# A change to a kernel

A Trainium2 kernel in raw Bass. Each change is traced through the code before it is run; then its result is given, and at the end why.

## The inputs

From the reference program:

~~~python
kernel_name = 'mk_recurrent_d1_jaxref_r8_96dd47'
~~~

The reference program's inputs, by name, type and shape:

~~~text
L0_attn_x: float32 [4, 256, 256]
L0_attn_ln1_w: float32 [256]
L0_attn_in_proj_w: float32 [4256, 256]
L0_attn_conv_w: float32 [2176, 1, 4]
L0_attn_conv_b: float32 [2176]
L0_attn_A_log: float32 [32]
L0_attn_D_param: float32 [32]
L0_attn_dt_bias: float32 [32]
L0_attn_mnorm_w: float32 [2048]
L0_attn_out_proj_w: float32 [256, 2048]
L0_attn_ln2_w: float32 [256]
L0_attn_mlp_in_w: float32 [2048, 256]
L0_attn_mlp_out_w: float32 [256, 1024]
L0_ffn_gate_w: float32 [8, 256]
L0_ffn_shared_wg: float32 [352, 256]
L0_ffn_shared_wu: float32 [352, 256]
L0_ffn_shared_wd: float32 [256, 352]
L0_ffn_exp_wg: float32 [8, 176, 256]
L0_ffn_exp_wu: float32 [8, 176, 256]
L0_ffn_exp_wd: float32 [8, 256, 176]
~~~

## The kernel

This version passes the check below. Parts that the changes do not touch are left out, as marked.

~~~python
from contextlib import ExitStack
import concourse.bass as bass
from concourse import mybir
from concourse.alu_op_type import AluOpType as ALU
ACT = mybir.ActivationFunctionType
F32 = mybir.dt.float32
F32R = mybir.dt.float32r
BF16 = mybir.dt.bfloat16
U32 = mybir.dt.uint32
AX_X = mybir.AxisListType.X
P = 128
BATCH, SEQ, HID = 4, 256, 256
TOK = BATCH * SEQ
TT = TOK // P
KH = HID // P
HEADS, HD, NST, TAPS = 32, 64, 64, 4
DIN = HEADS * HD
XCH = DIN + 2 * NST
CT = DIN // P
PAIRS = CT // 2
# ... lines 21 to 25 left out
FFP = FT * P
ROUTED_SCALE = 2.5
EPS = 1e-5
SPLIT = 3
NR = NE + 1
# ... lines 31 to 38 stand in the diff
RAW_PLACE = (0, 1, 2, 3) + (0, 2, 3, 1) * 2
SLOT = KH * (XCH - 1536)
SETUP = [(("xr", 0), 6), (("xr", 1), 3), (("xr", 2), 4), (("xr", 3), 5), (("dt", 0), 6), (("dt", 1), 3),
         (("dtt", 0), 7)]
ROUTE_STEP, COMB_STEP = 6, 8
XN_AT = {3: (0, 1), 5: (2, 3)}
ORDER = (0, 1, 2, 3, PAIRS, 4, 5, 6, 7)
def place(unit):
    return ORDER.index(unit)
def units_at(i, last):
    if i < 2:
        return [PAIRS - 2 + i]
    if last or i >= PAIRS:
        return []
    return ([PAIRS] if i == PAIRS - 2 else []) + [i - 2]
def convolved_at(i, last):
    return [PAIRS - 3] if i == 0 else units_at(i - 1, last)
def in_step(i, lag, prev):
# ... lines 57 to 63 stand in the diff
        if i < PAIRS:
            keys += [("xtr", i), ("z", i)]
# ... lines 66 to 72 stand in the diff
        if last and i == ROUTE_STEP:
            keys += [("gate", 0), ("gate", 1)]
        if last and i == ROUTE_STEP + 1:
            keys.append(("prob", 0))
        if last and i == COMB_STEP:
            keys += [("comb", 0), ("comb", 1)]
# ... lines 79 to 89 stand in the diff
MLP_ITEMS = MOE_ITEMS[:4]
EARLY = (("gate", 0), ("gate", 1), ("up", 0))
class Banks:
    def __init__(self):
        self.base = [0] * 8
    def phase(self, items, times=1, carried=None):
        base, seen, table = list(self.base), [0] * 8, {}
        for key, bank in items:
            table[key] = (bank, base[bank], seen[bank])
            seen[bank] += 1
        self.base = [b + times * n for b, n in zip(self.base, seen)]
        if carried is not None:
            key, bank = carried
            table[key] = (bank, base[bank], -1)
        return {k: (bank, b0, seen[bank], n) for k, (bank, b0, n) in table.items()}
# ... lines 105 to 112 stand in the diff
IN_LAST = BANKS.phase(sequence_items(True, True), 1, CARRIED)
IN_MOE = BANKS.phase(MOE_ITEMS, FT)
IN_MOE_ACC = BANKS.phase([(("acc", n), ACC + n) for n in range(4)])
IN_X1T = BANKS.phase([(("x1t", n), n) for n in range(4)])
IN_MLP = BANKS.phase(MLP_ITEMS, MT)
IN_MLP_ACC = BANKS.phase([(("acc", n), ACC + n) for n in range(4)])
def fills(table, key, it=0):
    bank, base, per, n = table[key]
    return bank, it * per + (base + n)
# ... lines 122 to 135 stand in the diff
A_LN = A_EXP + 1
# ... lines 137 to 142 stand in the diff
R_COMB = 2 + 2 * TT + 4 + 7
R_PART = R_COMB + 1
R_SPLIT = R_PART + 1
RA_HI, RA_MID = 1, 3
def build(nc, x, wx, wz, wo, wgu, wd, pack_a_in, pack_b_in, eye_in, sel_head_in, sel_exp_in, out):
    with ExitStack() as ctx:
        def sb(name, shape, dt=F32):
            return ctx.enter_context(nc.sbuf_tensor(name, shape, dt))
        def sem(name):
            return ctx.enter_context(nc.semaphore(name))
        wx_r = sb("wx_r", [P, 2, KH * XCH], F32R)
        wz_r = sb("wz_r", [P, 2, KH * DIN], F32R)
        wo_r = sb("wo_r", [P, 2, CT * HID], F32R)
        xrT = sb("xrT", [P, 2, KH, TOK], F32R)
        g_r = sb("g_r", [P, 2, 2, 512], F32R)
        wdt_r = sb("wdt_r", [P, 2, KH, P], F32R)
# ... lines 159 to 169 left out
        pack_a = sb("pack_a", [P, sum(n for _, n in PACK_A)])
        pack_b = sb("pack_b", [P, sum(n for _, n in PACK_B)])
# ... lines 172 to 176 left out
                col += n
        ident, ln1_sb, cb = small["ident"], small["ln1"], small["conv_b"]
        cw = small["conv_w"].rearrange("p (j s) -> p j s", s=TAPS)
        wdt_sb = small["wdt"].rearrange("p (k n) -> p k n", k=KH)
        wgate_sb = small["wgate"].rearrange("p (k n) -> p k n", k=KH)
# ... lines 182 to 188 stand in the diff
        st = sb("st", [P, 6, TT])
        xn_all = sb("xn_all", [P, TT, HID])
# ... lines 191 to 197 stand in the diff
        xsT_v = xsT[:, :].rearrange("p (j t) -> p j t", j=CT)
        bT = sb("bT", [NST, SEQ])
        cT = sb("cT", [NST, SEQ])
        acc = sb("acc", [P, 2, 2, SEQ])
        acc_bc = sb("acc_bc", [P, 1, SEQ])
        gsq = sb("gsq", [P, 512])
        s_sb = sb("s_sb", [P, SEQ + P])
        var_g = sb("var_g", [P, 2])
        rstd_g = sb("rstd_g", [P, 2])
# ... lines 207 to 217 stand in the diff
        hraw = arena[:, 6144:7168].rearrange("p (r n) -> p r n", r=2)
        sg = arena[:, 7168:8192].rearrange("p (r n) -> p r n", r=2)
        ssq_x1 = sb("ssq_x1", [P, TT])
        var_x1 = sb("var_x1", [P, TT])
        rstd_x1 = sb("rstd_x1", [P, TT])
        raw = [arena[:, SLOT * n:SLOT * n + SLOT] for n in range(4)]
        v, q_, neg, e, u, lnu, d, c_, f, dtT, dec, part = (
            arena[:, 4 * SLOT + SEQ * n:4 * SLOT + SEQ * (n + 1)] for n in range(12))
# ... lines 226 to 230 left out
        junk = xsT[:, 0:2048].rearrange("p (t n) -> p t n", t=TT)
        wgate_all = wgate_sb.unsqueeze(2).to_broadcast([P, KH, P // NE, NE])
        _, score, top, mask0, mask1, wsc, topf = (rk[:, 64 * n:64 * n + 64].rearrange("p (t e) -> p t e", t=TT)
                                                     for n in range(7))
        topi = rk[:, 448:512].bitcast(U32).rearrange("p (t e) -> p t e", t=TT)
# ... lines 236 to 255 left out
        v_step, a_step, p_step = sem("v_step"), sem("a_step"), sem("p_step")
# ... lines 257 to 267 left out
        def await_full(eng, table, key, it=0):
# ... lines 269 to 271 left out
        def await_free(eng, table, key, it=0):
            b, n = fills(table, key, it)
            if not (isinstance(n, int) and n == 0):
                eng.wait_ge(bank_free[b], n)
            return bank[b]
        def await_read(eng, table, key, it=0):
            b, n = fills(table, key, it)
            eng.wait_ge(bank_free[b], n + 1)
        def is_full(ins, table, key):
            ins.then_inc(bank_full[table[key][0]], 1)
        def is_free(ins, table, key):
            ins.then_inc(bank_free[table[key][0]], 1)
        def reached(eng, name, n):
            eng.wait_ge(S[name], n + CREDIT)
# ... lines 286 to 308 left out
        def at(b, n, size):
            return slice(b * n, b * n + size) if isinstance(b, int) else bass.ds(b * n, size)
# ... lines 311 to 315 left out
        def _(sp):
            sp.dma_start(xn_all[:, 0:2, :], x[:, 0:2, :]).then_inc(loaded_x[0], 16)
# ... lines 318 to 325 left out
            sp.dma_start(xn_all[:, 2:TT, :], x[:, 2:TT, :]).then_inc(loaded_x[1], 16)
# ... lines 327 to 331 left out
            for dst, src in ((pack_b, pack_b_in), (eye, eye_in), (sel_head, sel_head_in)):
                sp.dma_start(dst[:], src).then_inc(loaded_small[1], 16)
# ... lines 334 to 340 left out
            for q in range(BATCH):
                if q < 2:
                    reached(sp, "xs_ready", BATCH * UNITS)
                else:
                    await_read(sp, IN_LAST, ("xn", q - 2))
                sp.dma_start(acc[:, q % 2, :, :], x[:, 2 * q:2 * q + 2, :]).then_inc(loaded_xq[q % 2], 16)
            def weights(m, r):
                reached(sp, "gu_split", m - 1)
                sp.dma_start(raw_gu[:, r, :], wgu[at(m, P, P), :]).then_inc(loaded_gu[r], 16)
                reached(sp, "d_split", m - 1)
                sp.dma_start(raw_d[:, r, :], wd[at(m, P, P), :]).then_inc(loaded_d[r], 16)
# ... lines 352 to 358 left out
            await_read(sp, IN_LAST, ("op", 0))
# ... lines 360 to 378 left out
        def split_chunk(eng, n):
# ... lines 380 to 382 left out
            if w == 1:
                dst, hi = (wz_v[:, s, :, 512 * c:512 * c + 512] for s in (1, 0))
                src = src.rearrange("p (k n) -> p k n", k=KH)
            else:
                dst, hi = (wo_r[:, s, 1024 * c:1024 * c + 1024] for s in (1, 0))
            eng.tensor_tensor(dst, src, hi.bitcast(F32), ALU.subtract).then_inc(S["wzo_split"], 1)
        @block.vector
        def _(dve):
            steps = [0]
            def step(ins):
                steps[0] += 1
                ins.then_inc(v_step, 1)
                dve.wait_ge(v_step, steps[0])
            def many(made):
                for ins in made:
                    steps[0] += 1
                    ins.then_inc(v_step, 1)
                dve.wait_ge(v_step, steps[0])
# ... lines 401 to 405 left out
            step(dve.memset(comb_split[:], 0.0))
            def centre(g):
                a, b = LN_GROUPS[g]
                dve.wait_ge(loaded_x[g], 16)
                step(dve.reduce_sum(st[:, 0, a:b], xn_all[:, a:b, :], AX_X))
                step(dve.tensor_scalar(st[:, 1, a:b], st[:, 0, a:b], 1.0 / HID, None, ALU.mult))
                many([dve.tensor_scalar(xn_all[:, t, :], xn_all[:, t, :], st[:, 1, t:t + 1], None, ALU.subtract)
                      for t in range(a, b)])
                assert steps[0] == V_CENTRED[g], steps
            def norm_xr(g):
                a, b = LN_GROUPS[g]
                dve.wait_ge(p_step, P_RSTD * (g + 1))
# ... lines 418 to 426 stand in the diff
                for k in range(KH):
                    toks = slice(SEQ * q, SEQ * q + SEQ)
                    ins = dve.scalar_tensor_tensor(xrT[:, 1, k, toks], pb[:, 256 * k:256 * k + 256], ln1_sb[:, k:k + 1],
                                                   xrT[:, 0, k, toks].bitcast(F32), ALU.mult, ALU.subtract)
                is_free(ins, IN_SETUP, ("xr", q))
            def convolve(unit, table, it, turn, name="xp"):
                key = (name, unit)
                pb = await_full(dve, table, key, it)
                n = place(unit)
                reached(dve, "tap_ready", turn * UNITS + n + 1)
                n_tiles = 2 if unit < PAIRS else 1
                at0 = turn * CONV + n * 4 - (2 if n > place(PAIRS) else 0)
                for s in range(1, TAPS):
                    for jj in range(n_tiles):
                        if s > 1:
                            reached(dve, "conv_step", at0 + (s - 2) * n_tiles + jj + 1)
                        a = conv_place(unit)[:, jj, s:SEQ]
                        ins = dve.scalar_tensor_tensor(a, pb[:, jj * SEQ:jj * SEQ + SEQ - s],
                                                       cw[:, 2 * unit + jj, TAPS - 1 - s:TAPS - s], a, ALU.mult, ALU.add)
                        if s < TAPS - 1:
                            ins.then_inc(S["conv_step"], 1)
                is_free(ins, table, key)
            centre(0)
            centre(1)
# ... lines 451 to 457 stand in the diff
            convolve(ORDER[1], IN_FIRST, 0, 0)
            norm_xr(1)
            convolve(ORDER[2], IN_FIRST, 0, 0)
            for q in range(1, BATCH):
                split_xr(q)
# ... lines 463 to 469 stand in the diff
                rows = slice(HEADS * b, HEADS * b + HEADS)
                made.append(dve.tensor_scalar(v[rows, :], pb[rows, (b % 2) * SEQ:(b % 2) * SEQ + SEQ], dt_bias[rows, :], None,
                                              ALU.add))
            many(made)
            for n in range(2):
# ... lines 475 to 481 stand in the diff
            many([dve.tensor_scalar(d, u, -1.0, None, ALU.add), dve.tensor_scalar(f, e, -1.0, 1.0, ALU.mult, ALU.add),
                  dve.tensor_scalar(q_, v, 0.0, None, ALU.max)])
            step(dve.tensor_tensor(c_, e, d, ALU.subtract))
            step(dve.tensor_tensor(c_, c_, f, ALU.mult))
            dve.wait_ge(a_step, A_LN)
            step(dve.tensor_tensor(c_, c_, lnu, ALU.add))
            step(dve.tensor_tensor(dtT, q_, c_, ALU.add))
            assert steps[0] == V_DT
            convolve(ORDER[4], IN_FIRST, 0, 0)
            dve.wait_ge(a_step, A_DEC)
            step(dve.memset(dec[:, 0:1], 0.0))
            assert steps[0] == V_RESET
            dve.wait_ge(a_step, A_HI)
            step(dve.tensor_tensor(part, dec, hi, ALU.subtract))
            assert steps[0] == V_PART
            def by_head(s, whole):
                return [dve.tensor_copy(decay0[HEADS * s:HEADS * s + HEADS, SEQ * b:SEQ * b + SEQ],
                                        whole[HEADS * b:HEADS * b + HEADS, :]) for b in range(BATCH)]
            many(by_head(0, hi))
# ... lines 501 to 511 stand in the diff
                for ins in made:
                    r_steps[0] += 1
                    ins.then_inc(r_step, 1)
                dve.wait_ge(r_step, r_steps[0])
            def variance(key, table, it):
                pb = await_full(dve, table, key, it)
                ins = dve.tensor_scalar(var_g[:], pb[:, 0:2], 1.0 / DIN, EPS, ALU.mult, ALU.add)
                is_free(ins, table, key)
# ... lines 520 to 525 stand in the diff
                                                   ALU.mult, ALU.add)
# ... lines 527 to 548 stand in the diff
                    if last:
                        for q in XN_AT.get(i, ()):
                            dve.wait_ge(loaded_xq[q % 2], 16 * (q // 2 + 1))
                            for t in range(2):
                                tt = 2 * q + t
                                ins = dve.tensor_scalar(acc[:, q % 2, t, :], acc[:, q % 2, t, :], st[:, 1, tt:tt + 1],
                                                        st[:, 4, tt:tt + 1], ALU.subtract, ALU.mult)
                            ins.then_inc(S["xq_normed"], 1)
                    if i == 3 and prev:
                        residual(("op", -1), b - 1, table, it)
                    h = in_step(i, 1, prev)
# ... lines 560 to 617 left out
            def hidden(base, count, table, routed):
                for m, r, first, last in tiles(dve, count):
                    for u in range(2):
# ... lines 621 to 627 left out
                        await_read(dve, table, ("gate", u), m)
# ... lines 629 to 631 left out
                        dst = hraw[:, u, :]
                        ins = dve.tensor_tensor(dst, sg[:, u, :], pb[:, :], ALU.mult)
                        is_free(ins, table, ("up", u))
                        if routed:
                            pc = await_full(dve, table, ("comb", u), m)
                            await_read(dve, table, ("up", u), m)
                            ins = dve.tensor_tensor(dst, dst, pc[:, :], ALU.mult)
                            is_free(ins, table, ("comb", u))
                    if routed and isinstance(m, int) and m == 1:
                        reached(dve, "ssq_ready", 1)
                        dve.tensor_scalar(var_x1[:], ssq_x1[:], 1.0 / HID, EPS, ALU.mult, ALU.add).then_inc(S["var1_ready"], 1)
# ... lines 643 to 659 left out
            for n in range(4):
# ... lines 661 to 667 left out
                dst = xx[:, 2 * n:2 * n + 2, :]
                dve.tensor_tensor(dst, dst, prod, ALU.add).then_inc(S["out_ready"], 1)
        @block.scalar
        def _(act):
# ... lines 672 to 674 left out
            def squares(g):
                act.wait_ge(v_step, V_CENTRED[g])
                for t in range(*LN_GROUPS[g]):
                    ins = act.activation(junk[:, t, :], xn_all[:, t, :], ACT.Square, accum_out=st[:, 2, t:t + 1])
                    ins.then_inc(a_step, 1)
            def hi_xr(q):
                pb = await_full(act, IN_SETUP, ("xr", q))
                for k in range(KH):
                    ins = act.activation(xrT[:, 0, k, SEQ * q:SEQ * q + SEQ], pb[:, 256 * k:256 * k + 256], ACT.Copy,
                                         scale=ln1_sb[:, k:k + 1])
                ins.then_inc(S["xr_hi"], 1)
            def hi_chunk(n):
                w, c = divmod(n, NCH)
                act.wait_ge(loaded_raw[RAW_PLACE[n]], 16 * (n // 4 + 1))
                if w == 0:
                    a, size = WX_CHUNKS[c]
                    ins = act.activation(wx_v[:, 0, :, a:a + size], raw[c][:, 0:KH * size].rearrange("p (k n) -> p k n", k=KH),
                                         ACT.Copy)
                elif w == 1:
                    ins = act.activation(wz_v[:, 0, :, 512 * c:512 * c + 512],
                                         raw[RAW_PLACE[n]][:, 0:1024].rearrange("p (k n) -> p k n", k=KH), ACT.Copy)
                else:
                    reached(act, "wo_scaled", c + 1)
                    ins = act.activation(wo_r[:, 0, 1024 * c:1024 * c + 1024], raw[RAW_PLACE[n]][:, 0:1024], ACT.Copy)
                ins.then_inc(S["chunk_hi"], 1)
            def first_tap(unit, table, it, turn, name="xp"):
                pb = await_full(act, table, (name, unit), it)
                if unit == PAIRS:
                    gone = place(PAIRS) + 1 - UNITS
                else:
                    gone = place(unit - 2) + 1 if unit > 1 else unit - 1
                if not (isinstance(turn, int) and turn == 0 and gone <= 0):
                    reached(act, "xs_ready", turn * UNITS + gone)
                for jj in range(2 if unit < PAIRS else 1):
                    ins = act.activation(conv_place(unit)[:, jj, :], pb[:, jj * SEQ:jj * SEQ + SEQ], ACT.Identity,
                                         bias=cb[:, 2 * unit + jj:2 * unit + jj + 1],
                                         scale=cw[:, 2 * unit + jj, TAPS - 1:TAPS])
                ins.then_inc(S["tap_ready"], 1)
            def silu_conv(unit, table, it, name="xp"):
                await_read(act, table, (name, unit), it)
# ... lines 715 to 727 left out
            first_tap(ORDER[0], IN_FIRST, 0, 0)
            hi_chunk(3)
            first_tap(ORDER[1], IN_FIRST, 0, 0)
            hi_chunk(4)
            hi_chunk(5)
            act.wait_ge(a_step, A_SQUARES[1])
            silu_conv(ORDER[0], IN_FIRST, 0)
            first_tap(ORDER[2], IN_FIRST, 0, 0)
            act.wait_ge(loaded_small[1], SMALL[1])
            act.activation(wdt_r[:, 0], wdt_sb, ACT.Copy).then_inc(S["small_hi"], 1)
            for q in range(1, BATCH):
                hi_xr(q)
            hi_chunk(6)
            silu_conv(ORDER[1], IN_FIRST, 0)
            first_tap(ORDER[3], IN_FIRST, 0, 0)
            hi_chunk(7)
            silu_conv(ORDER[2], IN_FIRST, 0)
            first_tap(ORDER[4], IN_FIRST, 0, 0)
# ... lines 746 to 757 stand in the diff
            act.wait_ge(v_step, V_RESET)
            act.activation(hi, dec, ACT.Copy).then_inc(a_step, 1)
            pb = await_full(act, IN_SETUP, ("dtt", 0))
            is_free(act.activation(dt_tok[:, :, :].rearrange("p c n -> p (c n)"), pb[:, 0:2 * P], ACT.Copy), IN_SETUP,
# ... lines 762 to 769 stand in the diff
            def hi_gu(m, r):
                act.wait_ge(loaded_gu[r], (m - r) * 8 + 16)
                act.activation(wgu_r[:, r, 0].rearrange("p k g n -> p (k g n)"), raw_gu[:, r, :], ACT.Copy)\
                   .then_inc(S["gu_hi"], 1)
            def hi_d(m, r):
                act.wait_ge(loaded_d[r], (m - r) * 8 + 16)
# ... lines 776 to 786 stand in the diff
                        if i == 0:
                            reached(act, "xdt_ready", b * PAIRS)
                            act.activation(dt_seq[:], dt_tok[:, :, at(b, HEADS, HEADS)], ACT.Copy).then_inc(S["dt_ready"], 1)
                            reached(act, "dt_ready", b + 1)
                        for c in range(2):
                            for n in range(4):
                                cols = slice(HD * n, HD * n + HD)
                                ins = act.activation(xdt[:, i % 2, c, cols], pb[:, c * 256 + HD * n:c * 256 + HD * n + HD],
                                                     ACT.Copy, scale=dt_seq[:, c, 4 * i + n:4 * i + n + 1])
# ... lines 796 to 804 left out
                    if i == 0:
# ... lines 806 to 808 left out
                        ins = act.activation(s_sb[:], pb[:, 0:SEQ + P], ACT.Copy)
                        is_free(ins, table, ("s", 0))
                    for q in XN_AT.get(i, ()) if last else ():
                        pb = await_full(act, table, ("xn", q), it)
                        ins = act.activation(xnT[:, 0, :, SEQ * q:SEQ * q + SEQ], pb[:, :].rearrange("p (k t) -> p k t", k=KH),
                                             ACT.Copy)
                        ins.then_inc(S["xn_hi"], 1)
                    if last and i == 3:
                        act.activation(wgate_r[:, 0].rearrange("p k (c e) -> p k c e", e=NE), wgate_all, ACT.Copy)\
                           .then_inc(S["small_hi"], 1)
                    if last and i == ROUTE_STEP:
                        for n in range(2):
# ... lines 821 to 826 stand in the diff
                        if h == 0:
                            if prev:
                                await_full(act, table, ("ssq", -1), it)
                            dst = gsq[:, :]
                        else:
                            if h != 1 or prev:
                                reached(act, "gsq_ready", sums(b, h - 2 if h != 1 else -1))
                            dst = sq[:, h % 2, :]
                        act.activation(dst, y_sb[:, h % 2, :], ACT.Square).then_inc(S["sq_ready"], 1)
                        reached(act, "op_done", b * PAIRS + h - 1)
                        act.activation(g_r[:, 0, h % 2, :], y_sb[:, h % 2, :], ACT.Copy).then_inc(S["g_hi"], 1)
                    for unit in convolved_at(i, last):
                        own = i < 3
                        if unit < PAIRS and (prev or not own):
                            await_read(act, table, ("y", -1 if own else unit), it)
                        silu_conv(unit, table, it, "xp" if i > 0 else "carried")
                    if last and i == COMB_STEP:
# ... lines 844 to 847 left out
                        await_read(act, table, ("comb", 0), it)
                        await_read(act, table, ("comb", 1), it)
                        act.activation(comb_split[0:NR, :], combT[0:NR, :], ACT.Copy).then_inc(ra_step, 1)
                    if last and i == COMB_STEP + 1:
                        act.wait_ge(r_step, R_PART)
                        act.activation(cmid[0:NR, 0:TOK], cpart[0:NR, :], ACT.Copy).then_inc(ra_step, 1)
                        act.wait_ge(ra_step, RA_HI + 1)
                        act.activation(comb_split[32:32 + NR, :], cmid[0:NR, 0:TOK], ACT.Copy).then_inc(ra_step, 1)
            def hidden(base, count, table, routed):
                made = ("comb" if routed else "up")
                for m, r, first, last in tiles(act, count):
# ... lines 859 to 873 left out
                    if routed and isinstance(m, int) and m == 1:
                        await_read(act, IN_LAST, ("op", 0))
# ... lines 876 to 885 left out
            def high_half(table, made, m, u, r, n):
                await_read(act, table, (made, u), m)
                reached(act, "down_done", n - 4)
                act.activation(hid[:, r, 0, u * HALF:u * HALF + HALF], hraw[:, u, :], ACT.Copy).then_inc(S["h_hi"], 1)
            hidden(0, FT, IN_MOE, True)
            for q in range(4):
                pb = await_full(act, IN_X1T, ("x1t", q))
                for k in range(KH):
                    ins = act.activation(x1T[:, 0, k, SEQ * q:SEQ * q + SEQ], pb[:, 256 * k:256 * k + 256], ACT.Copy,
                                         scale=ln2_sb[:, k:k + 1])
# ... lines 896 to 898 left out
        def _(pool):
# ... lines 900 to 903 left out
            def step(ins):
                steps[0] += 1
                ins.then_inc(p_step, 1)
                pool.wait_ge(p_step, steps[0])
            for g, (a, b) in enumerate(LN_GROUPS):
                pool.wait_ge(a_step, A_SQUARES[g])
# ... lines 910 to 940 left out
            await_read(pool, IN_SETUP, ("dtt", 0))
# ... lines 942 to 945 left out
            def root(key, table, it):
                await_read(pool, table, key, it)
                pool.tensor_tensor(rstd_g[:], var_g[:], power[:, 0:2], ALU.pow).then_inc(S["rstd_ready"], 1)
            for b, table, it, prev, last in sequences(pool):
                for i in steps_of(last):
# ... lines 951 to 962 stand in the diff
                    if i == 2 and prev:
                        root(("ssq", -1), table, it)
                    h = in_step(i, 2, prev)
                    if h is not None:
# ... lines 967 to 969 left out
                    h = in_step(i, 1, prev)
                    if h is not None:
                        await_read(pool, table, ("y", h), it)
                        if h >= 0:
                            await_read(pool, table, ("z", h), it)
# ... lines 975 to 977 left out
                        pool.tensor_tensor(yv, yv, sz[:, h % 2, :], ALU.mult).then_inc(S["g_ready"], 1)
                    h = in_step(i, 2, prev)
                    if h is not None and h != 0:
# ... lines 981 to 983 left out
                        pool.tensor_tensor(gsq[:], gsq[:], sq[:, h % 2, :], ALU.add).then_inc(S["gsq_ready"], 1)
                    if i == PAIRS + 2:
                        root(("ssq", 0), table, it)
            for base, count, routed in ((0, FT, True), (FT, MT, False)):
                for m, r, first, last in tiles(pool, count):
# ... lines 989 to 994 left out
                    if not routed and first:
                        for n in range(4):
                            await_read(pool, IN_MOE_ACC, ("acc", n))
                        reached(pool, "x1r_ready", 1)
                        pool.tensor_tensor(xn_all[:], xn_all[:], gm, ALU.mult).then_inc(S["xx_step"], 1)
                    if not routed and isinstance(m, int) and m == 1:
                        reached(pool, "xx_step", 1)
                        pool.wait_ge(loaded_xx, 16)
                        pool.tensor_tensor(xx, xx, xn_all[:], ALU.add).then_inc(S["xx_step"], 1)
        @block.tensor
        def _(pe):
# ... lines 1006 to 1008 left out
            def transposes(table, key, it, tile):
                pb = await_free(pe, table, key, it)
# ... lines 1011 to 1014 left out
            def transpose_xr(q):
                pe.wait_ge(v_step, V_XR[0 if q == 0 else 1])
                transposes(IN_SETUP, ("xr", q), 0, lambda c: xr_tile(2 * q + c))
# ... lines 1018 to 1022 left out
            def project_x(unit, table, it, tokens):
                pb = await_free(pe, table, ("xp", unit), it)
# ... lines 1025 to 1034 left out
            await_read(pe, IN_SETUP, ("xr", 0))
# ... lines 1036 to 1041 left out
            for q in range(1, BATCH):
                await_read(pe, IN_SETUP, ("xr", q))
            pe.wait_ge(v_step, V_WDT)
            for n in range(2):
                pb = await_free(pe, IN_SETUP, ("dt", n))
# ... lines 1047 to 1053 left out
            pe.wait_ge(v_step, V_DT)
            pb = await_free(pe, IN_SETUP, ("dtt", 0))
# ... lines 1056 to 1059 left out
            pe.wait_ge(v_step, V_DECAY)
            def squares_sum(key, done, table, it):
                pb = await_free(pe, table, key, it)
# ... lines 1063 to 1068 left out
            def product_of(name, m, r, u, table, src, base):
                toks = slice(u * HALF, u * HALF + HALF)
                pb = await_free(pe, table, (name, u), m)
# ... lines 1072 to 1080 left out
                is_full(ins, table, (name, u))
            for b, table, it, prev, last in sequences(pe):
                toks = at(b, SEQ, SEQ)
                nxt = None if last else at(b + 1, SEQ, SEQ)
                for i in steps_of(last):
                    if i < PAIRS:
                        pb = await_free(pe, table, ("xtr", i), it)
                        if i > 3:
                            reached(pe, "xs_ready", b * UNITS + place(i) + 1)
                        for c in range(2):
                            for jj in range(2):
# ... lines 1092 to 1110 stand in the diff
                        for jj in range(2):
                            ins = project(pb[:, jj * SEQ:jj * SEQ + SEQ], wz_v, (2 * i + jj) * P, toks)
                        is_full(ins, table, ("z", i))
                    h = in_step(i, 1, prev)
                    if h is not None:
                        r = h % 2
                        pb = await_free(pe, table, ("y", h), it)
# ... lines 1118 to 1120 left out
                        for jj in range(2):
                            for hh in range(2):
                                n = 2 * jj + hh
                                rows = slice(HD * hh, HD * hh + HD)
                                pe.matmul(pb[rows, jj * SEQ:jj * SEQ + SEQ], xdt[:, r, 0, n * HD:n * HD + HD], m0[:, r, n, :],
                                          start=True, stop=False)
                                ins = pe.matmul(pb[rows, jj * SEQ + P:jj * SEQ + SEQ], xdt[:, r, 1, n * HD:n * HD + HD],
                                                m1[:, r, n, :], start=False, stop=True)
                        is_full(ins, table, ("y", h))
                    if i == 0:
                        reached(pe, "xs_ready", b * UNITS + place(PAIRS) + 1)
                        pb = await_free(pe, table, ("s", 0), it)
# ... lines 1133 to 1142 left out
                    if last and i == ROUTE_STEP:
                        reached(pe, "wgate_split", 1)
                        for q in range(BATCH):
                            await_read(pe, table, ("xn", q), it)
                        for n in range(2):
                            pb = await_free(pe, table, ("gate", n), it)
# ... lines 1149 to 1152 left out
                    if last and i == ROUTE_STEP + 1:
                        pb = await_free(pe, table, ("prob", 0), it)
                        for n in range(2):
                            await_read(pe, table, ("gate", n), it)
# ... lines 1157 to 1160 left out
                    if h is not None:
                        if h == 0:
                            if prev:
                                await_read(pe, table, ("op", -1), it)
                            else:
                                await_read(pe, IN_SETUP, ("dtt", 0))
# ... lines 1167 to 1178 left out
                        if h % PAIRS == PAIRS - 1:
                            reached(pe, "op_done", b * PAIRS + h + 1)
                            pe.sem_inc(bank_full[OPB], 1)
                    if last and i == COMB_STEP:
                        pe.wait_ge(r_step, R_COMB)
                        for n in range(2):
                            pb = await_free(pe, table, ("comb", n), it)
# ... lines 1186 to 1193 left out
            def hidden(base, count, table, acc_table, routed):
                src = xnT if routed else x1T
                def down(m, r, u, first, last, n):
                    if u == 0:
                        reached(pe, "d_split", m + (base + 1))
                    if first:
                        for h in (2 * u, 2 * u + 1):
                            await_free(pe, acc_table, ("acc", h))
# ... lines 1202 to 1215 left out
                for m, r, first, last in tiles(pe, count):
# ... lines 1217 to 1222 left out
                    for u in range(2):
                        if not routed and first:
                            for q in (2 * u, 2 * u + 1):
                                await_read(pe, IN_X1T, ("x1t", q))
# ... lines 1227 to 1240 left out
def kernel(**inputs):
    import numpy as np
# ... lines 1243 to 1245 left out
    a = {k: np.asarray(v) for k, v in inputs.items()}
    f32, bf16 = np.float32, ml_dtypes.bfloat16
# ... lines 1248 to 1250 left out
    gate_rows = np.concatenate([a["L0_ffn_exp_wg"].reshape(NE * FF, HID), a["L0_ffn_shared_wg"]])
    up_rows = np.concatenate([a["L0_ffn_exp_wu"].reshape(NE * FF, HID), a["L0_ffn_shared_wu"]])
    down_rows = np.concatenate([a["L0_ffn_exp_wd"].transpose(0, 2, 1).reshape(NE * FF, HID), a["L0_ffn_shared_wd"].T])
    pad = FFP - gate_rows.shape[0]
    gate_rows, up_rows, down_rows = (np.pad(w, ((0, pad), (0, 0))) for w in (gate_rows, up_rows, down_rows))
    owner = np.minimum(np.arange(FFP) // FF, NE)
    sel_exp = np.zeros((SPLIT * 32, FFP), bf16)
    sel_head = np.zeros((SPLIT * HEADS, HEADS), bf16)
# ... lines 1259 to 1269 stand in the diff
    gate_all, up_all = np.concatenate([gate_rows, mlp[:INTER]]), np.concatenate([up_rows, mlp[INTER:]])
    gu = np.stack([gate_all, up_all]).reshape(2, FT + MT, P, KH, P)
    small = {
        "ident": np.eye(P, dtype=f32),
        "ln1": a["L0_attn_ln1_w"].reshape(KH, P).T,
        "conv_w": a["L0_attn_conv_w"].reshape(CT + 1, P, TAPS).transpose(1, 0, 2),
        "conv_b": a["L0_attn_conv_b"].reshape(CT + 1, P).T,
        "wdt": np.tile(rows(proj[2 * DIN + 2 * NST:].T, KH), (1, 1, BATCH)),
        "wgate": rows(a["L0_ffn_gate_w"].T, KH),
        "iota": np.broadcast_to(np.arange(NE, dtype=f32), (P, TT, NE)),
        "d_col": np.repeat(a["L0_attn_D_param"], HD).reshape(CT, P).T,
        "mnorm": a["L0_attn_mnorm_w"].reshape(CT, P).T,
        "ln2": a["L0_attn_ln2_w"].reshape(KH, P).T,
        "dt_bias": np.tile(a["L0_attn_dt_bias"], BATCH),
        "a_log": np.tile(a["L0_attn_A_log"], BATCH),
    }
    arrays = {
        "x": a["L0_attn_x"].reshape(TT, P, HID).transpose(1, 0, 2),
# ... lines 1288 to 1300 left out
    for name, arr in arrays.items():
        arr = np.ascontiguousarray(arr)
        feed[f"in_{name}_dram"] = arr
        args.append(nc.dram_tensor(f"in_{name}_dram", arr.shape, mybir.dt.from_np(arr.dtype), kind="ExternalInput").ap())
# ... lines 1305 to 1309 left out
~~~

## The check

Each version is built for the chip and then run in the instruction-level simulator with its race detector on. The run must end, and the outputs must be finite and agree with the reference within bounds. A version can fail by a data race, a semaphore race, a deadlock, NaN or inf, wrong values, a read of memory that it has not written, or a refusal by the build. The simulator fills memory that was never written with NaN and refuses most reads of bytes that still belong to an earlier tile.

## Change 1, to the kernel above

~~~diff
--- before.py
+++ after.py
@@ -31,8 +31,8 @@
 HALF = TOK // 2
 CREDIT = 4
 CONV = PAIRS * 4 + 2
-RING = (0, 1, 2)
-BC0A, BC0B, BC1, YB, OPB = 3, 4, 5, 6, 7
+RING = (0, 1, 2, 5)
+BCA, BCB, YB, OPB = 3, 4, 6, 7
 GATE, UP, COMB, ACC = 0, 2, 3, 4
 WX_CHUNKS = [(0, 512), (512, 512), (1024, 512), (1536, XCH - 1536)]
 NCH = 4
@@ -57,7 +57,7 @@
     h = i - lag
     return h if (0 <= h < PAIRS or (h < 0 and prev)) else None
 def first_projection():
-    return [(("xp", u), RING[(n + 2) % 3]) for n, u in enumerate(ORDER[:place(PAIRS - 3) + 1])]
+    return [(("xp", u), RING[(n + 1) % 4]) for n, u in enumerate(ORDER[:place(PAIRS - 3) + 1])]
 def sequence_items(prev, last):
     keys, ys = [], []
     for i in range(PAIRS + 3 if last else PAIRS):
@@ -66,7 +66,7 @@
         if i == 0:
             keys.append(("s", 0))
         if i == 2:
-            keys.append(("ssq", -1) if prev else None)
+            keys += [("ssq", -1) if prev else None, None]
         keys += [("xp", u) for u in units_at(i, last)]
         if last:
             keys += [("xn", q) for q in XN_AT.get(i, ())]
@@ -79,11 +79,11 @@
         h = in_step(i, 1, prev)
         if h is not None:
             ys.append((("y", h), YB))
-    items = [(k, RING[n % 3]) for n, k in enumerate(keys) if k]
+    items = [(k, RING[n % 4]) for n, k in enumerate(keys) if k]
     for i in range(PAIRS):
-        items += [(("bc0a", i), BC0A), (("bc0b", i), BC0B), (("bc1", i), BC1)]
+        items += [(("bca", i), BCA), (("bcb", i), BCB)]
     if last:
-        items.append((("ssq", 0), BC0A))
+        items.append((("ssq", 0), BCA))
     return items + ys + ([(("op", -1), OPB)] if prev else []) + ([(("op", 0), OPB)] if last else [])
 MOE_ITEMS = [(("gate", u), GATE + u) for u in range(2)] + [(("up", u), UP) for u in range(2)] + [
     (("comb", u), COMB) for u in range(2)]
@@ -105,8 +105,8 @@
 BANKS = Banks()
 IN_SETUP = BANKS.phase(SETUP)
 IN_FIRST = BANKS.phase(first_projection())
-CARRIED = (("carried", PAIRS - 3), RING[2])
-assert all([k for k, b in items if b == RING[2]][-1] == ("xp", PAIRS - 3)
+CARRIED = (("carried", PAIRS - 3), RING[3])
+assert all([k for k, b in items if b == RING[3]][-1] == ("xp", PAIRS - 3)
            for items in (first_projection(), sequence_items(False, False), sequence_items(True, False)))
 IN_BEGIN = BANKS.phase(sequence_items(False, False), 1, CARRIED)
 IN_SEQ = BANKS.phase(sequence_items(True, False), BATCH - 2, CARRIED)
@@ -122,14 +122,14 @@
 LN_GROUPS = ((0, 2), (2, TT))
 P_RSTD = 8
 V_CENTRED = [1 + 2 + 2, 1 + 4 + TT]
-V_XR = [V_CENTRED[1] + 2, V_CENTRED[1] + 4 + TT - 2]
+V_XR = [V_CENTRED[1] + 2, V_CENTRED[1] + TT]
 V_WDT = V_XR[1] + 1
-V_NEG = V_WDT + (TT - 2) + BATCH + 1
+V_NEG = V_WDT + BATCH + 1
 V_U = V_NEG + 1
 V_DT = V_U + 7
 V_RESET = V_DT + 1
 V_PART = V_RESET + 1
-V_DECAY = V_PART + BATCH + 1 + 2 * BATCH + 2
+V_DECAY = V_PART + BATCH + 1 + 2 * BATCH
 A_SQUARES = [2, TT]
 A_NEGA = TT + 2
 A_EXP = A_NEGA + 1
@@ -137,6 +137,7 @@
 A_DEC = A_LN + 1
 A_HI = A_DEC + 1
 A_MID = A_HI + 1
+A_XN = A_MID + TT
 PACK_A = (("ident", P), ("ln1", KH), ("conv_w", (CT + 1) * TAPS), ("conv_b", CT + 1))
 PACK_B = (("wdt", KH * P), ("wgate", KH * NE), ("iota", TT * NE), ("d_col", CT), ("mnorm", CT), ("ln2", KH),
           ("dt_bias", 1), ("a_log", 1))
@@ -182,7 +183,7 @@
         iota = small["iota"].rearrange("p (t e) -> p t e", t=TT)
         dcol, mn, ln2_sb = small["d_col"], small["mnorm"], small["ln2"]
         dt_bias, neg_a = small["dt_bias"], small["a_log"]
-        eye = sb("eye", [P, 2, 512])
+        eye = sb("eye", [P, 2 * SEQ])
         sel_head = sb("sel_head", [SPLIT * HEADS, HEADS], BF16)
         ones = sb("ones", [P, 1])
         power = sb("power", [P, TT])
@@ -191,7 +192,6 @@
         dt_tok = sb("dt_tok", [P, 2, BATCH * HEADS])
         dt_seq = sb("dt_seq", [P, 2, HEADS])
         decay0 = sb("decay0", [SPLIT * HEADS, TOK], BF16)
-        decay1 = sb("decay1", [SPLIT * HEADS, BATCH * P], BF16)
         comb_split = sb("comb_split", [SPLIT * 32, TOK], BF16)
         rk = sb("rk", [P, 672])
         xsT = sb("xsT", [P, CT * SEQ])
@@ -207,11 +207,10 @@
         arena = sb("arena", [P, 8192])
         m0 = arena[:, 0:2048].rearrange("p (r h t) -> p r h t", r=2, h=4)
         m1 = arena[:, 2048:3072].rearrange("p (r h t) -> p r h t", r=2, h=4)
-        xtok = arena[:, 3072:4096].rearrange("p (r c n) -> p r c n", r=2, c=2)
-        xdt = arena[:, 4096:5120].rearrange("p (r c n) -> p r c n", r=2, c=2)
+        sq = arena[:, 4096:5120].rearrange("p (r n) -> p r n", r=2)
+        xdt = arena[:, 7168:8192].rearrange("p (r c n) -> p r c n", r=2, c=2)
         sz = arena[:, 5120:6144].rearrange("p (r n) -> p r n", r=2)
         y_sb = arena[:, 6144:7168].rearrange("p (r n) -> p r n", r=2)
-        sq = arena[:, 7168:8192].rearrange("p (r n) -> p r n", r=2)
         gm = arena[:, 0:2048].rearrange("p (q n) -> p q n", q=TT)
         xx = arena[:, 2048:4096].rearrange("p (q n) -> p q n", q=TT)
         x1r = arena[:, 4096:6144].rearrange("p (q n) -> p q n", q=TT)
@@ -418,9 +417,6 @@
                 many([dve.tensor_scalar(xr_tile(t), xn_all[:, t, :], st[:, 5, t:t + 1], None, ALU.mult)
                       for t in range(a, b)])
                 assert steps[0] == V_XR[g], steps
-            def norm_xn(g):
-                many([dve.tensor_scalar(xn_all[:, t, :], xn_all[:, t, :], st[:, 4, t:t + 1], None, ALU.mult)
-                      for t in range(*LN_GROUPS[g])])
             def split_xr(q):
                 pb = await_full(dve, IN_SETUP, ("xr", q))
                 reached(dve, "xr_hi", q + 1)
@@ -451,7 +447,6 @@
             norm_xr(0)
             split_wx(dve, 0, "wx_split")
             split_xr(0)
-            norm_xn(0)
             split_wx(dve, 1, "wx_split")
             split_wx(dve, 2, "wx_split")
             convolve(ORDER[0], IN_FIRST, 0, 0)
@@ -463,7 +458,7 @@
             reached(dve, "small_hi", 1)
             many([dve.tensor_tensor(wdt_r[:, 1], wdt_sb, wdt_r[:, 0].bitcast(F32), ALU.subtract)])
             assert steps[0] == V_WDT, (steps, V_WDT)
-            norm_xn(1)
+            convolve(ORDER[3], IN_FIRST, 0, 0)
             made = []
             for b in range(BATCH):
                 pb = await_full(dve, IN_SETUP, ("dt", b // 2))
@@ -475,7 +470,6 @@
                 dve.sem_inc(bank_free[IN_SETUP[("dt", n)][0]], 1)
             step(dve.scalar_tensor_tensor(neg, v, -1.0, v, ALU.mult, ALU.min))
             assert steps[0] == V_NEG
-            convolve(ORDER[3], IN_FIRST, 0, 0)
             dve.wait_ge(a_step, A_EXP)
             step(dve.tensor_scalar(u, e, 1.0, None, ALU.add))
             assert steps[0] == V_U
@@ -501,11 +495,9 @@
             dve.wait_ge(a_step, A_MID)
             step(dve.tensor_tensor(lo, part, mid, ALU.subtract))
             many(by_head(1, mid) + by_head(2, lo))
-            step(dve.tensor_copy(decay1[:, :].rearrange("h (b t) -> h b t", b=BATCH),
-                                 decay0[:, :].rearrange("h (b c t) -> h b c t", b=BATCH, c=2)[:, :, 1, :]))
-            step(dve.memset(decay1[:, :].rearrange("h (b t) -> h b t", b=BATCH)[:, :, 0:1], 0.0))
             assert steps[0] == V_DECAY, (steps, V_DECAY)
             convolve(ORDER[5], IN_FIRST, 0, 0)
+            convolve(PAIRS - 3, IN_BEGIN, 0, 0, "carried")
             split_chunk(dve, 11)
             r_steps = [0]
             def route(made):
@@ -520,6 +512,7 @@
             def residual(key, seq, table, it):
                 pb = await_full(dve, table, key, it)
                 reached(dve, "rstd_ready", seq + 1)
+                dve.wait_ge(a_step, A_XN)
                 for c in range(2):
                     xc = xn_all[:, at(seq, 2, 2), :][:, c, :]
                     ins = dve.scalar_tensor_tensor(xc, pb[:, c * HID:c * HID + HID], rstd_g[:, c:c + 1], xc,
@@ -527,22 +520,24 @@
                 is_free(ins, table, key)
             for b, table, it, prev, last in sequences(dve):
                 for i in steps_of(last):
-                    for unit in convolved_at(i, last):
+                    for unit in convolved_at(i, last) if i > 0 or prev else ():
                         convolve(unit, table, it, b if i < 3 else b + 1, "xp" if i > 0 else "carried")
                     if i == 0 and not prev:
                         reached(dve, "wzo_split", 2 * NCH)
                     if i < PAIRS:
                         r = i % 2
                         slot_free(dve, table, i, it)
-                        scans = (("bc0a", m0[:, r, 0:2, :], 0), ("bc0b", m0[:, r, 2:4, :], 0), ("bc1", m1[:, r, :, :], 1))
-                        for name, dst, e_ in scans:
+                        for n, name in enumerate(("bca", "bcb")):
                             pa = await_full(dve, table, (name, i), it)
-                            ins = dve.tensor_tensor_scan(dst.rearrange("p h t -> p (h t)"), pa[:, :], eye[:, e_, :],
-                                                         0.0, ALU.mult, ALU.add)
+                            dst = m0[:, r, 2 * n:2 * n + 2, :].rearrange("p h t -> p (h t)")
+                            dve.tensor_tensor_scan(dst, pa[:, :], eye[:], 0.0, ALU.mult, ALU.add)
+                            for hh in range(2):
+                                ins = dve.tensor_tensor_scan(m1[:, r, 2 * n + hh, :], pa[:, hh * SEQ + P:hh * SEQ + SEQ],
+                                                             ident, 0.0, ALU.mult, ALU.add)
                             is_free(ins, table, (name, i))
                         if i == 0:
                             await_read(dve, table, ("s", 0), it)
-                        await_read(dve, table, ("bc0a", i), it)
+                        await_read(dve, table, ("bca", i), it)
                         mm = m0[:, r, 0:2, :]
                         dve.tensor_tensor(mm, mm, s_sb[:, 0:SEQ].unsqueeze(1).to_broadcast([P, 2, SEQ]), ALU.mult)\
                            .then_inc(S["m0_ready"], 1)
@@ -746,12 +741,11 @@
             act.activation(neg_a, neg_a, ACT.Exp).then_inc(a_step, 1)
             act.wait_ge(a_step, A_SQUARES[1] + 1)
             act.mul(neg_a, neg_a, -1.0).then_inc(a_step, 1)
-            hi_chunk(8)
             act.wait_ge(v_step, V_NEG)
             act.activation(e, neg, ACT.Exp).then_inc(a_step, 1)
             act.wait_ge(v_step, V_U)
             act.activation(lnu, u, ACT.Ln).then_inc(a_step, 1)
-            hi_chunk(9)
+            hi_chunk(8)
             act.wait_ge(v_step, V_DT)
             act.wait_ge(a_step, A_NEGA)
             act.activation(dec, dtT, ACT.Exp, scale=neg_a).then_inc(a_step, 1)
@@ -762,8 +756,10 @@
                     ("dtt", 0))
             act.wait_ge(v_step, V_PART)
             act.activation(mid, part, ACT.Copy).then_inc(a_step, 1)
+            hi_chunk(9)
             first_tap(ORDER[5], IN_FIRST, 0, 0)
             silu_conv(ORDER[3], IN_FIRST, 0)
+            first_tap(PAIRS - 3, IN_BEGIN, 0, 0, "carried")
             hi_chunk(10)
             hi_chunk(11)
             silu_conv(ORDER[4], IN_FIRST, 0)
@@ -776,11 +772,11 @@
                 act.activation(wd_r[:, r, 0, :], raw_d[:, r, :], ACT.Copy).then_inc(S["d_hi"], 1)
             for b, table, it, prev, last in sequences(act):
                 for i in steps_of(last):
-                    for unit in convolved_at(i, last):
+                    for unit in convolved_at(i, last) if i > 0 or prev else ():
                         first_tap(unit, table, it, b if i < 3 else b + 1, "xp" if i > 0 else "carried")
                     if i == 0 and not prev:
                         silu_conv(ORDER[5], IN_FIRST, 0)
-                        reached(act, "wzo_split", 2 * NCH)
+                        act.wait_ge(v_step, V_DECAY)
                     if i < PAIRS:
                         pb = await_full(act, table, ("xtr", i), it)
                         slot_free(act, table, i, it)
@@ -821,6 +817,8 @@
                             pb = await_full(act, table, ("gate", n), it)
                             ins = act.activation(probT[:, 512 * n:512 * n + 512], pb[0:NE, :], ACT.Exp, scale=-1.0)
                             is_free(ins, table, ("gate", n))
+                    if not prev:
+                        act.activation(xn_all[:, i, :], xn_all[:, i, :], ACT.Copy, scale=st[:, 4, i:i + 1]).then_inc(a_step, 1)
                     h = in_step(i, 2, prev)
                     if h is not None:
                         reached(act, "g_ready", b * PAIRS + h + 1)
@@ -951,12 +949,11 @@
                     if i < PAIRS:
                         r = i % 2
                         slot_free(pool, table, i, it)
-                        await_read(pool, table, ("bc0b", i), it)
+                        await_read(pool, table, ("bcb", i), it)
                         if i == 0:
                             await_read(pool, table, ("s", 0), it)
                         mm = m0[:, r, 2:4, :]
                         pool.tensor_tensor(mm, mm, s_sb[:, 0:SEQ].unsqueeze(1).to_broadcast([P, 2, SEQ]), ALU.mult)
-                        await_read(pool, table, ("bc1", i), it)
                         ins = pool.tensor_tensor(m1[:, r, :, :], m1[:, r, :, :],
                                                  s_sb[:, SEQ:SEQ + P].unsqueeze(1).to_broadcast([P, 4, P]), ALU.mult)
                         ins.then_inc(S["m_rest_ready"], 1)
@@ -1092,19 +1089,13 @@
                                 ins = pe.transpose(pb[:, c * 256 + jj * P:c * 256 + jj * P + P],
                                                    xsT_v[:, 2 * i + jj, c * P:c * P + P], ident)
                         is_full(ins, table, ("xtr", i))
-                        for n, name in enumerate(("bc0a", "bc0b")):
+                        for n, name in enumerate(("bca", "bcb")):
                             pb = await_free(pe, table, (name, i), it)
                             for hh in range(2):
                                 h = 4 * i + 2 * n + hh
                                 ins = pe.matmul(pb[:, hh * SEQ:hh * SEQ + SEQ], sel_head[:, h:h + 1].to_broadcast([SPLIT * HEADS, P]),
                                                 decay0[:, toks], start=True, stop=True)
                             is_full(ins, table, (name, i))
-                        pb = await_free(pe, table, ("bc1", i), it)
-                        for hh in range(4):
-                            h = 4 * i + hh
-                            ins = pe.matmul(pb[:, hh * P:hh * P + P], sel_head[:, h:h + 1].to_broadcast([SPLIT * HEADS, P]),
-                                            decay1[:, at(b, P, P)], start=True, stop=True)
-                        is_full(ins, table, ("bc1", i))
                         if i % 2 == 0 and not prev:
                             reached(pe, "wzo_split", i // 2 + 1)
                         pb = await_free(pe, table, ("z", i), it)
@@ -1259,11 +1250,9 @@
     for s in range(SPLIT):
         sel_exp[32 * s + owner, np.arange(FFP)] = 1
         sel_head[HEADS * s + np.arange(HEADS), np.arange(HEADS)] = 1
-    eye = np.zeros((P, 2, 512), f32)
+    eye = np.zeros((P, 2 * SEQ), f32)
     for h in range(2):
-        eye[np.arange(P), 0, h * SEQ + np.arange(P)] = 1
-    for h in range(4):
-        eye[np.arange(P), 1, h * P + np.arange(P)] = 1
+        eye[np.arange(P), h * SEQ + np.arange(P)] = 1
     wxT = rows(proj[DIN:2 * DIN + 2 * NST].T, KH)
     wzT = rows(proj[:DIN].T, KH)
     mlp = a["L0_attn_mlp_in_w"]
~~~

### Trace

Step 1. The hunks in order.
- Banks: `RING` becomes (0,1,2,5). `BC0A/BC0B/BC1` become `BCA`=3 and `BCB`=4.
- `first_projection` uses `RING[(n + 1) % 4]`.
- `sequence_items` gains a None key at i==2, uses modulo 4, and drops `bc1`.
- `CARRIED` moves to `RING[3]`, bank 5.
- The `V_*` constants shrink and `A_XN` is new.
- `eye` becomes [128,512]. `decay1` and `xtok` go.
- `sq` moves to arena 4096:5120 and `xdt` to 7168:8192.
- `norm_xn` goes from DVE. ACT now scales `xn_all` in sequence 0.
- `convolve(ORDER[3])` moves up, and the carried convolution and tap of unit 5 move ahead of the loop.
- The bc scans read one bank for both m0 and m1.
- ACT's `hi_chunk(8)` and `hi_chunk(9)` move. Its wait on `wzo_split` becomes `v_step >= V_DECAY`.
- Pool and PE lose the bc1 waits and fills. The host `eye` follows.

Step 2. Do the step counts agree? `V_CENTRED` = [5, 13]. `norm_xr(0)` adds 2, giving 15 = 13+2. `norm_xr(1)` adds 6, giving 21 = 13+8. The wdt split gives 22. Four `made` entries plus `neg` give 27 = `V_WDT + BATCH + 1`. The two removed decay1 steps match the -2 in `V_DECAY`. Convolutions do not touch `v_step`. The asserts hold.

Step 3. Does the carried assert hold? Keys of a non-last sequence:
- i=0: xtr, z, s, xp6 (n=0..3).
- i=1: xtr, z, xp7 (4..6).
- i=2: xtr, z, ssq or None, None, xp0 (7..11).
- i=3, 4 and 5: three each (12..20).
- i=6: xtr, z, xp8, xp4 (21..24).
- i=7: xtr, z, xp5 (25..27).

27 % 4 = 3, so xp5 is the last on bank 5. In `first_projection`, `place(5)` = 6, so seven units exist, and n=6 gives `RING[7 % 4]` = bank 5. The assert passes, so table construction raises no error here.

Step 4. Which banks does the first projection now use, beside the setup? ORDER[:7] = 0,1,2,3,8,4,5. With (n+1)%4 the banks are 1, 2, 5, 0, 1, 2, 5. `SETUP`, which the diff leaves alone, has `(("xr", 3), 5)`. Formerly RING was (0,1,2) and SETUP used 3 to 7, so the two phases shared no bank. Now bank 5 carries xr3 and then xp of unit 2.

`BANKS.phase(SETUP)` leaves base[5] = 1. In IN_FIRST, ("xp", 2) therefore gets base 1 and n 0, and `fills` returns (5, 1). On bank 5 the table order is xr3 as fill 0, xp2 as fill 1, xp5 as fill 2.

Step 5. Does the code fill and free bank 5 in that order? PE's `project_x` opens with `pb = await_free(pe, table, ("xp", unit), it)`. For unit 2 that is `eng.wait_ge(bank_free[5], 1)`; n is 1, so the n == 0 exemption does not apply. The only release before it is xr3's, at the end of `split_xr(3)` on DVE: `is_free(ins, IN_SETUP, ("xr", q))`. The `dve.sem_inc(bank_free[IN_SETUP[("dt", n)][0]], 1)` lines touch banks 6 and 3, and `dtt` touches 7.

DVE's program reads `convolve(ORDER[1], ...)`, `norm_xr(1)`, `convolve(ORDER[2], IN_FIRST, 0, 0)`, then `for q in range(1, BATCH): split_xr(q)`. ORDER[2] is unit 2. Its `convolve` starts with `await_full(dve, table, key, it)` on bank 5, fill 1, and then needs `tap_ready` 3. So DVE cannot reach `split_xr(3)` until PE has projected unit 2, and PE cannot project unit 2 until `split_xr(3)` has released the bank.

Step 6. Could ACT or a hidden line break the circle? ACT has `first_tap(ORDER[2], IN_FIRST, 0, 0)`, which opens with `await_full` on the same fill, before `for q in range(1, BATCH): hi_xr(q)`. `hi_xr(3)` is what raises `xr_hi` to 4, which `split_xr(3)` needs through `reached(dve, "xr_hi", q + 1)`. So ACT is stuck at the same point, and a second cycle runs through it.

The body of `await_full` is left out. With fill index 1 it has to await `bank_full[5]` = 2 to mean anything. Even were it met by xr3's own fill, DVE would next wait for `tap_ready` and read the wrong bank contents. PE's order of projection and xr transposes is partly left out. Either order fails: with xr3 transposed first, the bank is still unreleased; with the projection first, PE blocks at once. The waits sit in each engine's own program ahead of the releases, so no timing helps.

Step 7. The rest, briefly. Arena: `raw` covers 0:5120 (SLOT = 1280) and v..part cover 5120:8192 by 256. The new `xdt` covers f, dtT, dec and part. Their last readers are DVE's `lo` step and PE's dtt transpose. `V_DECAY` and ACT's own `await_full` of dtt cover both. The new `sq` overlaps raw[3]; its first write, at h=1, follows `g_ready`. That depends on y, on `m0_ready` and on DVE's `reached(dve, "wzo_split", 2 * NCH)`. That closes.

Step 8. `xn_all` scaling: ACT does eight increments, i=0..7 of sequence 0, so `a_step` reaches `A_MID + 8` = `A_XN`. `residual` waits for that first in sequence 1 at i=3. ACT's writes follow `V_DECAY`, later than `norm_xr`'s reads and the wait for rstd. Closed.

Step 9. The merged scan: row columns P..2P of each head give m1, with `ident` seeding the diagonal. The dropped memset of the first decay column is harmless, since the state starts at 0.0 and the multiply by a finite factor gives 0. Both scans precede `is_free`, and Pool's read of m1 is covered by the `bcb` release. No fault there.

Step 10. Weighing: one fault was found, and it is certain on every schedule. PE waits for bank 5 to be released by xr3, DVE waits in `convolve(ORDER[2])` before `split_xr(3)`, and ACT waits in `first_tap(ORDER[2])` before `hi_xr(3)`. It is met in the setup, before any scan, so the forecast is that the run stalls there.

Verdict before the run: it deadlocks (chance of passing: 4 in 100).

### Result

The version deadlocked.

~~~text
DeadlockException: Deadlock detected!
simulate(): machine quiescent with 49 timeline(s) still parked — deadlock:
  core 0 I-1631: parked on SemWait { wait: SyncWait { sync_type: semaphore, id: 105, ant_name: Some("bank_full5"), wait_mode: sem_ge_imm, wait_value: Some(2), wait_reg: None }, receive_overhead_ns: 4 }
  core 0 I-236: parked on SemWait { wait: SyncWait { sync_type: semaphore, id: 105, ant_name: Some("bank_full5"), wait_mode: sem_ge_imm, wait_value: Some(2), wait_reg: None }, receive_overhead_ns: 11 }
  core 0 I-2892: parked on SemWait { wait: SyncWait { sync_type: semaphore, id: 137, ant_name: Some("chunk_hi"), wait_mode: sem_ge_imm, wait_value: Some(11), wait_reg: None }, receive_overhead_ns: 35 }
[cut]
~~~

## Trying a fix

Steps 4 to 6 already found this. Both printed `bank_full5` waits want value 2, the fill of unit 2 behind xr3's fill in bank 5. `SETUP` must place xr 3 outside the new `RING`; bank 7 is free until `dtt`. The `chunk_hi` wait for 11 is likely downstream; the message is cut.

~~~diff
--- before.py
+++ after.py
@@ -39,5 +39,5 @@
 RAW_PLACE = (0, 1, 2, 3) + (0, 2, 3, 1) * 2
 SLOT = KH * (XCH - 1536)
-SETUP = [(("xr", 0), 6), (("xr", 1), 3), (("xr", 2), 4), (("xr", 3), 5), (("dt", 0), 6), (("dt", 1), 3),
+SETUP = [(("xr", 0), 6), (("xr", 1), 3), (("xr", 2), 4), (("xr", 3), 7), (("dt", 0), 6), (("dt", 1), 3),
          (("dtt", 0), 7)]
 ROUTE_STEP, COMB_STEP = 6, 8
~~~

Unit 2 becomes fill 0 of bank 5 and needs no release. In bank 7, xr 3 is fill 0 and `dtt` fill 1; PE passes `await_read` of xr 3 before `dtt`, so that wait closes. Later `op` fills take their base from the table and shift by one. The risk is a left-out line that counts bank 7 by hand, or a second fault in the loop that the early stall hid. Neither shows in the printed waits. Chance of passing: 77 in 100.

The patched version passed the check.

The pass confirms that the shared bank 5 was the fault and the check met no second one behind it; the patched version was not run on a chip. The patch cures the cycle and keeps the four-bank `RING`. It gives up little: `dtt` now follows xr 3 in bank 7, but PE already waited for xr 3 to be read. The `chunk_hi` wait is downstream by the printed ACT code: `hi_chunk(6)` to `hi_chunk(11)` all stand after `first_tap(ORDER[2], ...)`, where ACT is stuck, though the line that waits for 11 is left out. The risk in uncounted lines was a guess at left-out code.

## Why change 1 failed

The deciding rule is the code's own fill counting: a later fill of a bank waits for the release of the earlier one, even across phases, so neither that release nor anything it needs may stand behind a wait on the later fill. Before the change `RING = (0, 1, 2)` kept the projection off every setup bank.

A chip would hang too, since the waits stand ahead of the releases in each engine's own program. The Trainium skill's page "Debugging Trainium Hangs" lists unsatisfiable semaphore waits as a cause.

The trace in hindsight. Steps 4 and 5 decided it, and they hold; step 6 added the ACT side. Recounted: banks 1, 2, 5, 0, 1, 2, 5; key 27 on bank 5; `V_NEG` 27; SLOT 1280. Step 6 rested on the left-out body of `await_full` and on the partly hidden PE order. The message's wait value settles the first. The second did not matter, because both orders end blocked. The clean closings in steps 7 to 9 agree with the patched version, which keeps those lines and passed. The trace named no second fault, and the run of the patched version showed none.

To carry over. When a phase takes up a bank that it did not use before, list every other phase that uses that bank. Then check, on each engine whose program holds the earlier fill's release or a step that the release needs, that these stand before the first wait for the later fill.
